# A change to a kernel

A Trainium2 kernel in raw Bass. Each change is traced through the code before it is run; then its result is given, and at the end why.

## The inputs

The reference program's inputs, by name, type and shape:

~~~text
x: float32 [4, 1024, 1024]
fside_BxSxS_0: float32 [4, 1024, 1024]
cond_512: float32 [4, 256]
L0_cond_w: float32 [1024]
L0_cond_u: float32 [1024]
L0_ffn_weight: float32 [1024, 1024]
L0_ffn_bias: float32 [1024]
~~~

## The kernel

This version passes the check below.

~~~python
from contextlib import ExitStack
import concourse.bass as bass
from concourse import mybir
from concourse.alu_op_type import AluOpType as ALU
P = 128
F32 = mybir.dt.float32
F16 = mybir.dt.float16
BF16 = mybir.dt.bfloat16
ACT = mybir.ActivationFunctionType
AX = mybir.AxisListType
E30 = 10686474581524.463
CAP = 30.0
DEN_MIN = 1e-8
LN_BIAS = 2.0 ** -60
S_MIN = 2.0 ** -40
HI_SCALE = 2.0 ** -4
LO_GAIN = 2.0 ** 14
SIGN = 0.5
TINY = 2.0 ** -126
TINY_GAIN = 2.0 ** 24
SEED = 2
def bi_wkv_binary_ffn(nc, x, k, cond, w, u, weight, bias, out):
    B, T, C = x.shape
    CT = C // P
    TT = T // P
    H = 512
    NH = T // H
    TH = H // P
    N = B * CT
    LAG = CT + 1
    TD = cond.shape[1]
    LAST = N - CT
    NO = 4
    SOON = N - 6
    NX = 3
    NV = 3
    PLAIN = range(TT // 2 + 1, TT)
    assert T == C and NH == 2 and CT == 8 and N == 32
    MORE = {19: 23, 20: 26, 21: 28, 22: 30, 23: 32, 24: 32, 25: 36, 26: 39, 27: 42, 28: 45}
    def made(n):
        return 0 if n < LAG else 2 * LAST if n > N - 4 else MORE.get(n, 2 * (n - LAG + 1))
    CLEARED = {9: 0, 23: 32, 25: 35, 26: 38, 27: 41, 28: 44, 29: 47}
    def cleared(n):
        if n < LAG or n >= N - 2:
            return 0 if n < LAG else 2 * LAST
        return CLEARED.get(n, made(n) if made(n) == made(n - 1) else made(n) - 1)
    copied = {u - 1: n for n in range(N) for u in range(cleared(n - 1), cleared(n))}
    copied[2 * LAST - 1] = N - 2
    copied[4 * CT - 1] = LAST
    copied[4 * CT + 1] = LAST + 2
    added = []
    for m in range(LAST):
        n = copied[2 * m + 1] + 1
        while added.count(n) >= (2 if n >= LAST else 1) or added and n < added[-1]:
            n += 1
        added.append(n)
    assert added[-1] < N
    def turns(n):
        return n < SOON and (n % 3 == 0 or n == CT)
    def hurried(n):
        return 2 <= n < LAST and turns(n - 1)
    def put_off(n):
        return 0 < n < CT and turns(n)
    def summed(n):
        return [m for m in range(LAST) if added[m] == n]
    def tile_of(a, n):
        return a.rearrange("b (q p) (c f) -> b c p q f", p=P, f=P)[n // CT, n % CT]
    with ExitStack() as ctx:
        def sb(name, shape, dt=F32):
            return ctx.enter_context(nc.sbuf_tensor(name, shape, dt))
        def ps(name, shape, dt=F32):
            return ctx.enter_context(nc.psum_tensor(name, shape, dt))
        def sem(name):
            return ctx.enter_context(nc.semaphore(name))
        k_nat = [sb(f"k_nat{p}", [P, TT, P]) for p in range(2)]
        x_nat = [sb(f"x_nat{p}", [P, TT, P]) for p in range(NX)]
        terms = sb("terms", [P, 2 + NV, T])
        ek = [terms[:, p, :] for p in range(2)]
        ekv = [terms[:, 2 + p, :] for p in range(NV)]
        euk = [sb(f"euk{p}", [P, T]) for p in range(2)]
        own = [sb(f"own{p}", [P, T]) for p in range(2)]
        rec = [sb(f"rec{p}", [P, T]) for p in range(2)]
        wkv = [sb(f"wkv{p}", [P, T]) for p in range(2)]
        y_fm = [sb(f"y_fm{p}", [P, T]) for p in range(2)]
        o_nat = [sb(f"o_nat{p}", [P, TT, P]) for p in range(NO)]
        x_end = sb("x_end", [P, TT - 2, C])
        orow = sb("orow", [P, C])
        y_start = sb("y_start", [P, 2])
        acts = sb("acts", [P, 2, 2 * CT, T], F16)
        sgn = sb("sgn", [P, CT, C], F16)
        w_nat = y_fm
        junk = o_nat[2][:, :, :].rearrange("p q f -> p (q f)")
        park = [acts[:, 0, i, :].bitcast(F32) for i in range(CT)]
        s_nat = [o_nat[p][:, 0:TT // 2, :].rearrange("p q f -> p (q f)").bitcast(F16) for p in range(2)]
        ident = sb("ident", [P, P])
        ident16 = sb("ident16", [P, P], F16)
        rows = x_end[0:3 * CT, 0, 0:P]
        wub = sb("wub", [P, 3 * CT])
        cond4 = x_end[0:B, 1, 0:TD]
        csum = sb("csum", [B, 1])
        ecs = sb("ecs", [P, B])
        tf1 = sb("tf1", [P, B])
        tf = sb("tf", [P, B])
        half = sb("half", [P, B])
        gain = sb("gain", [P, B])
        ew = sb("ew", [P, CT])
        eew = sb("eew", [P, CT])
        dec = sb("dec", [P, N])
        onem = sb("onem", [P, N])
        scl = sb("scl", [P, N])
        back = sb("back", [P, N])
        ucol = sb("ucol", [P, N])
        bcol = sb("bcol", [P, N])
        asum = sb("asum", [P, CT])
        oscale = sb("oscale", [P, N])
        lnb = sb("lnb", [P, 1])
        tiny = sb("tiny", [P, 1])
        cap = sb("cap", [P, 1])
        lscl = sb("lscl", [P, N])
        iscl = sb("iscl", [P, N])
        capped = sb("capped", [P, N])
        kT = ps("kT", [P, T])
        sT = ps("sT", [P, T])
        prod = ps("prod", [P, NH, H])
        yT = ps("yT", [P, TH, P])
        cols = ps("cols", [P, H])
        cols_ps = cols[:, 0:2 * N].rearrange("p (a n) -> p a n", a=2)
        dec_ps, back_ps = cols_ps[:, 0, :], cols_ps[:, 1, :]
        wT = prod[:, 0, :].bitcast(F16).rearrange("p (c f) -> p c f", c=CT)
        wub_ps = yT[:, :, :].rearrange("p q f -> p (q f)")[:, 0:3 * CT]
        csum_ps = prod[:, 1, 0:B]
        s_par, s_cond, s_id, s_rows, s_wub, s_csum, s_every, s_ew, s_eew, s_ecs, s_const, s_ucol, s_dve, s_osc, s_gain = (
            sem(a) for a in ("s_par", "s_cond", "s_id", "s_rows", "s_wub", "s_csum", "s_every", "s_ew", "s_eew", "s_ecs",
                             "s_const", "s_ucol", "s_dve", "s_osc", "s_gain"))
        k_in, w_in, num_in = ([sem(f"{a}{p}") for p in range(2)] for a in ("k_in", "w_in", "num_in"))
        x_in = [sem(f"x_in{p}") for p in range(NX)]
        k_first = [sem(f"k_first{i}") for i in range(NH)]
        s_head, s_scl, s_lscl, s_capped = (sem(a) for a in ("s_head", "s_scl", "s_lscl", "s_capped"))
        o_out = [sem(f"o_out{p}") for p in range(NO)]
        x_out = [sem(f"x_out{b}") for b in range(B - 1)]
        t_in = {j: sem(f"t_in{j}") for j in PLAIN}
        t_out = [sem(f"t_out{q}") for q in range(TT)]
        b_in = [sem(f"b_in{q}") for q in range(TT)]
        s_tail, s_plain, s_soon = sem("s_tail"), sem("s_plain"), sem("s_soon")
        st = {a: sem("d_" + a) for a in (
            "kT", "below", "expE", "expU", "sig", "sT", "clamp", "val", "own", "Fd", "Fn", "starts", "yd", "yn", "den",
            "ln", "rec", "chk", "two", "inv", "gate", "base", "hi", "hib", "lo",
            "prod", "ev", "yT", "yc", "abs", "sgn", "wT", "wTc", "orow", "orow_sb", "early", "early_sb", "soon", "nat", "weighed", "joined", "scaled", "whole",
            "res", "prior_hi", "prior_hib", "prior_lo", "last_den", "last_ln", "last_rec", "last_chk", "last_inv", "last_gate",
            "last_base", "last_hi", "last_hib", "last_lo")}
        def seed(eng, *steps):
            for a in steps:
                eng.sem_inc(st[a], SEED)
        def done(eng, a, n):
            eng.wait_ge(st[a], n + 1 + SEED)
        def k_landed(eng, n):
            eng.wait_ge(k_in[n % 2], (n - 1 if n % 2 else n - 2) * 8 + 16)
        def landed(eng, sems, n, p):
            eng.wait_ge(sems[p], (n - p) * 8 + 16)
        def x_landed(eng, n):
            eng.wait_ge(x_in[n % NX], n // NX * 16 + 16)
        def flags(n):
            return dict(wt=int(n < CT), nxt=int(n + 1 < N), nxt3=int(n + 3 < N),
                        mid=int(1 <= n), low=int(2 <= n), late=int(LAG <= n))
        def run(step):
            for n in range(N):
                step(n, n % 2, **flags(n))
        yT_flat = yT[:, :, :].rearrange("p q f -> p (q f)")
        bank = [kT[:, 0:H], kT[:, H:T], prod[:, 0, :], yT_flat, prod[:, 1, :], cols[:, :], sT[:, H:T], sT[:, 0:H]]
        park_bank = [prod[:, 0, :], prod[:, 1, :], prod[:, 0, :], yT_flat, prod[:, 1, :], prod[:, 0, :], yT_flat,
                     prod[:, 1, :]]
        def made_in(u):
            return yT_flat if u == 4 * CT else prod[:, u % 2, :]
        def time_half(i):
            return slice(H, T) if i == 0 else slice(0, H)
        def x_of(n):
            return x_end[:, n - SOON, :].rearrange("p (q f) -> p q f", q=TT) if n >= SOON else x_nat[n % NX][:, :, :]
        def o_tail(j):
            if 3 <= j < TT - 2:
                return x_end[:, j - 3, :]
            if j == TT - 1:
                return x_end[:, 3, :]
            a = x_nat[(j + 2) % NX] if j < 3 else k_nat[0]
            return a[:, :, :].rearrange("p q f -> p (q f)")
        def rows_of(j):
            q = (j + TT // 2) % TT
            return slice(q * P, (q + 1) * P)
        def natural(a, j):
            return a[B - 1, rows_of(j), :]
        block = ctx.enter_context(nc.Block())
        @block.sync
        def _(sp):
            for i, a in enumerate((w, u, bias)):
                sp.dma_start(x_end[i * CT:(i + 1) * CT, 0, 0:P], a.rearrange("(c p) -> c p", p=P)).then_inc(s_par, 16)
            sp.dma_start(cond4, cond).then_inc(s_cond, 16)
            sp.wait_ge(s_par, 48)
            sp.wait_ge(s_cond, 16)
            sp.dma_start(k_nat[1][:, :, :], tile_of(k, 1)).then_inc(k_in[1], 16)
            def load_x(n):
                sp.dma_start(x_nat[n % NX][:, :, :], tile_of(x, n)).then_inc(x_in[n % NX], 16)
            def load_tail(j):
                sp.wait_ge(b_in[j], 16)
                sp.dma_start(o_tail(j), natural(out, j)).then_inc(t_in[j], 16)
            def fill(b, q):
                t = slice(q * P, (q + 1) * P)
                sp.dma_start(out[b, t, :], x[b, t, :]).then_inc(x_out[b], 16)
            def fill_last(j):
                sp.dma_start(natural(out, j), natural(x, j)).then_inc(t_out[j], 16)
            load_x(0)
            load_x(1)
            def step(n, p, wt, nxt, nxt3, mid, low, late):
                if wt:
                    done(sp, "sgn", n - 2)
                    done(sp, "abs", n - 2)
                    sp.dma_start(w_nat[p][:, :], weight.rearrange("(o p) i -> o p i", p=P)[n])\
                      .then_inc(w_in[p], 16)
                if n == 0:
                    load_x(2)
                if mid and n + 2 < SOON:
                    done(sp, "sT", n - 1)
                    load_x(n + 2)
                if nxt3:
                    done(sp, "kT", n + 1)
                    sp.dma_start(k_nat[1 - p][:, :, :], tile_of(k, n + 3)).then_inc(k_in[1 - p], 16)
                if 2 <= n < 8:
                    sp.dma_start(x_of(SOON + n - 2), tile_of(x, SOON + n - 2)).then_inc(s_soon, 16)
                if n == N - 2:
                    done(sp, "sT", N - 4)
                    load_tail(5)
                    done(sp, "kT", N - 2)
                    load_tail(6)
                if n == N - 1:
                    done(sp, "sT", N - 3)
                    load_tail(7)
                if 1 <= n <= 3 * TT:
                    fill((n - 1) // TT, (n - 1) % TT)
                if 1 <= n <= TT:
                    fill_last(n - 1)
            run(step)
            for j in PLAIN:
                for h in range(NH):
                    done(sp, "res", 2 * j + h)
                    if j == TT - 1:
                        sp.dma_start(natural(out, j)[:, h * H:(h + 1) * H], o_tail(j)[:, h * H:(h + 1) * H])\
                          .then_inc(s_plain, 16)
                if j < TT - 1:
                    sp.dma_start(natural(out, j), o_tail(j)).then_inc(s_plain, 16)
            sp.wait_ge(s_plain, 16 * len(PLAIN) + 16)
            for p in range(NO):
                sp.wait_ge(o_out[p], 16 * len(range(p, LAST, NO)))
            sp.wait_ge(s_tail, 16 * (TT - len(PLAIN)))
        @block.gpsimd
        def _(pool):
            seed(pool, "chk", "inv", "base", "lo")
            pool.memset(ident[:, :], 1.0).then_inc(s_id, 1)
            pool.wait_ge(s_id, 1)
            pool.affine_select(out=ident[:, :], in_=ident[:, :], compare_op=ALU.is_equal, fill=0.0, base=0,
                               pattern=[[-1, P]], channel_multiplier=1).then_inc(s_id, 1)
            def low_half(n, p):
                done(pool, "hib", n)
                pool.tensor_tensor(acts[:, 1, n % (2 * CT), :], wkv[p][:, :], rec[p][:, :], ALU.subtract)\
                    .then_inc(st["lo"], 1)
            def biases(j):
                pool.wait_ge(t_out[j], 16)
                pool.dma_start(natural(out, j), bias.unsqueeze(0).to_broadcast([P, C]), accum_op=ALU.add)\
                    .then_inc(b_in[j], 16)
            def store(m):
                done(pool, "yc", 2 * m + 1)
                pool.wait_ge(x_out[m // CT], 16 * TT)
                pool.dma_start(tile_of(out, m), o_nat[m % NO][:, :, :], accum_op=ALU.add)\
                    .then_inc(o_out[m % NO], 16)
            def base(n):
                done(pool, "gate", n)
                landed(pool, num_in, n, n % 2)
                pool.tensor_tensor(wkv[n % 2][:, :], wkv[n % 2][:, :], ekv[n % NV], ALU.mult).then_inc(st["base"], 1)
            def step(n, p, wt, nxt, nxt3, mid, low, late):
                W, R = wkv[1 - p][:, :], rec[1 - p][:, :]
                ready = summed(n)
                if low:
                    base(n - 2)
                if n < N - 1 and not hurried(n - 1):
                    for m in ready[0:1]:
                        store(m)
                    ready = ready[1:]
                if 3 <= n < TT + 3:
                    biases(n - 3)
                if mid:
                    done(pool, "rec", n - 1)
                    done(pool, "lo", n - 3)
                    pool.tensor_tensor(W, euk[1 - p][:, :], R, ALU.mult).then_inc(st["chk"], 1)
                if low and not hurried(n):
                    low_half(n - 2, p)
                if mid:
                    done(pool, "two", n - 1)
                    pool.tensor_tensor(W, W, R, ALU.mult).then_inc(st["inv"], 1)
                done(pool, "yn", n)
                pool.dma_start(ekv[n % NV], own[p][:, :], accum_op=ALU.add).then_inc(num_in[p], 16)
                if hurried(n):
                    done(pool, "den", n)
                    low_half(n - 2, p)
                if n == N - 1:
                    base(n - 1)
                for m in ready:
                    store(m)
            run(step)
            def join(i):
                j, o = TT // 2 + i // 2, slice(i % 2 * H, (i % 2 + 1) * H)
                pool.tensor_tensor(park[i], park[i], orow[:, o], ALU.mult).then_inc(st["weighed"], 1)
                pool.wait_ge(st["weighed"], i - 1)
                pool.wait_ge(t_in[j], 16)
                pool.tensor_tensor(o_tail(j)[:, o], o_tail(j)[:, o], park[i], ALU.add).then_inc(st["joined"], 1)
            pool.wait_ge(st["last_base"], 2)
            pool.wait_ge(st["orow_sb"], 1)
            pool.wait_ge(st["early_sb"], CT)
            join(2)
            for j in range(TT - len(PLAIN)):
                join(3 + j)
                done(pool, "res", 2 * j + 1)
                pool.wait_ge(b_in[j], 16)
                pool.dma_start(natural(out, j), o_tail(j), accum_op=ALU.add).then_inc(s_tail, 16)
        @block.tensor
        def _(pe):
            seed(pe, "kT", "sT", "prod", "yT", "wT")
            def turn(dst, src, what, one):
                for q in range(src):
                    ins = pe.transpose(dst(q), what(q), one)
                return ins
            def k_turn(n, p):
                k_landed(pe, n)
                done(pe, "own", n - 1)
                turn(lambda q: kT[:, q * P:(q + 1) * P], TT, lambda q: k_nat[p][:, q, :],
                     ident[:, :]).then_inc(st["kT"], 1)
            def s_turn(n):
                if n < SOON:
                    done(pe, "sig", n)
                else:
                    pe.wait_ge(st["soon"], n - SOON + 1)
                done(pe, "gate", n - 1)
                turn(lambda q: sT[:, q * P:(q + 1) * P], TT, lambda q: x_of(n)[:, q, :],
                     ident[:, :]).then_inc(st["sT"], 1)
            def w_turn(n, p):
                done(pe, "sgn", n)
                done(pe, "wTc", n - 1)
                turn(lambda c: wT[:, c, :], CT, lambda c: s_nat[p][:, c * P:(c + 1) * P],
                     ident16[:, :]).then_inc(st["wT"], 1)
            def product(u, tiles):
                m, h = u // 2, u % 2
                for c in tiles:
                    for part, view in enumerate((sgn[:, :, :], sgn[:, :, :].bitcast(BF16))):
                        ins = pe.matmul(made_in(u), view[:, c, m % CT * P:m % CT * P + P],
                                        acts[:, part, m // CT % 2 * CT + c, h * H:(h + 1) * H],
                                        start=(part == 0 and c == 0), stop=(part == 1 and c == CT - 1))
                return ins
            def part(u, lo, hi):
                done(pe, "lo", u // (2 * CT) * CT + hi - 1)
                product(u, range(lo, hi))
            def rest(u):
                done(pe, "lo", u // (2 * CT) * CT + CT - 1)
                product(u, range(CT - 1, CT)).then_inc(st["prod"], 1)
            def unit(u):
                done(pe, "lo", u // (2 * CT) * CT + CT - 1)
                done(pe, "ev", u - 2)
                product(u, range(CT)).then_inc(st["prod"], 1)
            def turned(u):
                if 0 <= u < 2 * LAST:
                    done(pe, "ev", u)
                    done(pe, "yc", u - 1)
                    turn(lambda q: yT[:, q, :], TH,
                         lambda q: y_fm[u // 2 % 2][:, u % 2 * H + q * P:u % 2 * H + (q + 1) * P],
                         ident[:, :]).then_inc(st["yT"], 1)
            def begun(i):
                done(pe, "lo", N - 6)
                across(TT + i, park_bank[i], range(CT - 5), True, False)
                done(pe, "lo", N - 5)
                across(TT + i, park_bank[i], range(CT - 5, CT - 4), False, True).then_inc(st["early"], 1)
            def across(v, dst, tiles, begin, end):
                for c in tiles:
                    for part, view in enumerate((sgn[:, :, :], sgn[:, :, :].bitcast(BF16))):
                        ins = pe.matmul(dst, acts[:, part, LAST // CT % 2 * CT + c, rows_of(v // 2)],
                                        view[:, c, v % 2 * H:(v % 2 + 1) * H],
                                        start=(begin and part == 0 and c == tiles[0]),
                                        stop=(end and part == 1 and c == tiles[-1]))
                return ins
            pe.wait_ge(s_id, 2)
            pe.wait_ge(s_par, 48)
            pe.transpose(wub_ps, rows, ident[0:3 * CT, 0:3 * CT]).then_inc(s_rows, 1)
            pe.wait_ge(s_csum, 1)
            pe.matmul(csum_ps, csum[:, 0:1].to_broadcast([B, P]), ident[0:B, 0:B], start=True, stop=True)\
              .then_inc(s_every, 1)
            for i in range(NH):
                pe.wait_ge(k_first[i], 16)
                for q in range(i * TH, (i + 1) * TH):
                    ins = pe.transpose(kT[:, q * P:(q + 1) * P], k_nat[0][:, q, :], ident[:, :])
                ins.then_inc(s_head if i == 0 else st["kT"], 1)
            def step(n, p, wt, nxt, nxt3, mid, low, late):
                if n >= N - 2:
                    s_turn(n - 1)
                if n == N - 2:
                    done(pe, "ev", 2 * LAST - 2)
                    begun(0)
                    k_turn(n + 1, 1 - p)
                    turned(2 * LAST - 1)
                    begun(1)
                    pe.wait_ge(st["early_sb"], 1)
                    begun(2)
                    done(pe, "yc", 2 * LAST - 1)
                    begun(3)
                    pe.wait_ge(st["early_sb"], 2)
                    begun(4)
                    pe.wait_ge(st["early_sb"], 3)
                    begun(5)
                if n == N - 1:
                    pe.wait_ge(st["early_sb"], 4)
                    begun(6)
                    pe.wait_ge(st["early_sb"], 5)
                    begun(7)
                if n >= N - 2:
                    return
                units = list(range(made(n - 1), made(n)))
                sooner = N - 6 <= n
                if sooner:
                    s_turn(n - 1)
                first = n % CT == 1 and n >= LAG
                ahead = n == LAST
                split = units[0:3 if n == LAST + 1 else 2] if first else ()
                if mid and not sooner:
                    s_turn(n - 1)
                    k_turn(n + 1, 1 - p)
                if n == 0:
                    k_turn(n + 1, 1 - p)
                if put_off(n - 1):
                    w_turn(n - 1, 1 - p)
                if first and n != LAST + 1:
                    done(pe, "ev", units[0] - 2)
                    part(units[0], 0, CT - 1)
                elif units and not first:
                    unit(units[0])
                if sooner:
                    k_turn(n + 1, 1 - p)
                if ahead:
                    turned(made(n) - 1)
                    for u in (made(n) + 1, made(n) + 2):
                        part(u, 0, CT - 2)
                    done(pe, "yc", made(n) - 1)
                    part(made(n), 0, CT - 2)
                    for u in range(made(n), made(n) + 3):
                        part(u, CT - 2, CT - 1)
                if first and n != LAST + 1:
                    done(pe, "ev", units[1] - 2)
                    part(units[1], 0, CT - 1)
                if first:
                    rest(units[0])
                if n == LAST + 1:
                    rest(units[1])
                    rest(units[2])
                    turned(units[0])
                    unit(units[3])
                    turned(units[1])
                    units = ()
                if n == LAST + 2:
                    turned(units[0] - 2)
                for u in units[0:1]:
                    turned(u - 1)
                for u in units[1:]:
                    if u in split:
                        rest(u)
                    else:
                        unit(u)
                    turned(u - 1)
                if wt and not put_off(n):
                    w_turn(n, p)
                if not wt and not late:
                    done(pe, "wTc", CT - 1)
                    pe.wait_ge(s_osc, 1)
                    turn(lambda c: prod[:, c // TH, c % TH * P:(c % TH + 1) * P], CT,
                         lambda c: oscale[:, LAST + c:LAST + c + 1].to_broadcast([P, P]),
                         ident[:, :]).then_inc(st["orow"], 1)
                    pe.wait_ge(st["orow_sb"], 1)
            run(step)
            done(pe, "own", N - 1)
            done(pe, "lo", N - 4)
            for v in (0, 1):
                across(v, bank[v], range(CT - 3), True, False)
            pe.wait_ge(st["early_sb"], 6)
            across(2, bank[2], range(CT - 3), True, False)
            pe.wait_ge(st["early_sb"], 7)
            across(3, bank[3], range(CT - 3), True, False)
            s_turn(N - 1)
            pe.wait_ge(st["early_sb"], 8)
            across(4, bank[4], range(CT - 3), True, False)
            done(pe, "lo", N - 3)
            for v in range(5):
                across(v, bank[v], range(CT - 3, CT - 2), False, False)
            done(pe, "yd", N - 1)
            across(5, bank[5], range(CT - 2), True, False)
            pe.wait_ge(st["last_gate"], 1)
            across(6, bank[6], range(CT - 2), True, False)
            def ended(v, lo):
                across(v, bank[v % TT], range(lo, CT), v >= TT, True).then_inc(st["nat"], 1)
            pe.wait_ge(st["prior_lo"], 1)
            pe.wait_ge(st["last_lo"], 1)
            for v in range(5):
                ended(v, CT - 2)
            pe.wait_ge(st["last_gate"], 2)
            across(7, bank[7], range(CT - 2), True, False)
            for v in range(5, TT):
                ended(v, CT - 2)
            pe.wait_ge(st["prior_lo"], 2)
            pe.wait_ge(st["last_lo"], 2)
            for v in range(TT, 2 * TT):
                done(pe, "res", v - TT)
                ended(v, CT - 4)
        @block.scalar
        def _(act):
            seed(act, "below", "expE", "expU", "sig", "ln", "rec", "two", "hi", "hib", "ev", "yc", "abs", "sgn", "wTc")
            for i in range(NH):
                act.dma_start(k_nat[0][:, i * TH:(i + 1) * TH, :], tile_of(k, 0)[:, i * TH:(i + 1) * TH, :])\
                   .then_inc(k_first[i], 16)
            act.preload_act_table_set("natural_log_exp_and_others")
            act.wait_ge(s_wub, 1)
            act.activation(ew[:, :], wub[:, 0:CT], ACT.Exp).then_inc(s_ew, 1)
            act.wait_ge(s_ew, 1)
            act.activation(eew[:, :], ew[:, :], ACT.Exp, scale=-1.0).then_inc(s_eew, 1)
            act.wait_ge(s_every, 1)
            act.activation(ecs[:, :], csum_ps, ACT.Exp, scale=-1.0).then_inc(s_ecs, 1)
            def exps(n, p):
                done(act, "kT", n)
                done(act, "den", n - 2)
                act.activation(ek[p], kT[:, :], ACT.Relu, scale=-1.0, bias=cap[:, 0:1]).then_inc(st["below"], 1)
                act.wait_ge(s_capped, 1)
                done(act, "below", n - 1)
                act.activation(ek[p], ek[p], ACT.Exp, scale=-1.0, bias=capped[:, n:n + 1]).then_inc(st["expE"], 1)
                act.activation(euk[p][:, :], kT[:, :], ACT.Exp, bias=ucol[:, n:n + 1])\
                   .then_inc(st["expU"], 1)
            def evac(u):
                m, h = u // 2, u % 2
                act.wait_ge(s_osc, 1)
                done(act, "prod", u)
                if u >= 4:
                    done(act, "yT", u - 4)
                act.activation(y_fm[m % 2][:, h * H:(h + 1) * H], made_in(u), ACT.Identity,
                               scale=oscale[:, m:m + 1], bias=bcol[:, m:m + 1]).then_inc(st["ev"], 1)
            def y_copy(u):
                m, h = u // 2, u % 2
                if h == 0 and m >= NO:
                    act.wait_ge(o_out[m % NO], m // NO * 16)
                done(act, "yT", u)
                act.copy(o_nat[m % NO][:, h * TH:(h + 1) * TH, :], yT[:, :, :]).then_inc(st["yc"], 1)
            def clear(lo, hi):
                for u in range(lo, hi):
                    evac(u)
                    if u >= 1:
                        y_copy(u - 1)
            def inverse(n, p):
                done(act, "den", n)
                done(act, "lo", n - 2)
                act.activation(rec[p][:, :], euk[p][:, :], ACT.Ln, bias=lnb[:, 0:1]).then_inc(st["ln"], 1)
                done(act, "ln", n)
                act.activation(rec[p][:, :], rec[p][:, :], ACT.Exp, scale=-1.0).then_inc(st["rec"], 1)
            def halves(n, p):
                if n >= 2 * CT:
                    done(act, "prod", n // CT * 2 * CT - 2 * CT - 1)
                high = acts[:, 0, n % (2 * CT), :]
                act.mul(high, wkv[p][:, :], 1.0 / LO_GAIN).then_inc(st["hi"], 1)
                done(act, "hi", n)
                act.mul(rec[p][:, :], high, LO_GAIN).then_inc(st["hib"], 1)
            def signs(n, p):
                landed(act, w_in, n, p)
                done(act, "abs", n - 1)
                act.activation(junk, w_nat[p][:, :], ACT.Abs, accum_out=asum[:, n:n + 1])\
                   .then_inc(st["abs"], 1)
                done(act, "wT", n - 2)
                act.activation(s_nat[p], w_nat[p][:, :], ACT.Sign, scale=TINY_GAIN, bias=tiny[:, 0:1])\
                   .then_inc(st["sgn"], 1)
            def turned_signs(n):
                done(act, "wT", n)
                act.mul(sgn[:, :, n * P:(n + 1) * P], wT, SIGN).then_inc(st["wTc"], 1)
            def early_out(i):
                act.wait_ge(st["early"], i + 1)
                act.copy(park[i], park_bank[i]).then_inc(st["early_sb"], 1)
            act.wait_ge(s_const, 4)
            act.wait_ge(s_ucol, 2)
            act.wait_ge(s_head, 1)
            act.activation(ek[0][:, 0:H], kT[:, 0:H], ACT.Exp)
            done(act, "kT", 0)
            act.activation(ek[0][:, H:T], kT[:, H:T], ACT.Exp).then_inc(st["expE"], 1)
            act.activation(euk[0][:, :], kT[:, :], ACT.Exp, bias=ucol[:, 0:1]).then_inc(st["expU"], 1)
            act.dma_start(k_nat[0][:, :, :], tile_of(k, 2)).then_inc(k_in[0], 16)
            act.wait_ge(s_scl, 1)
            act.activation(lscl[:, :], scl[:, :], ACT.Ln).then_inc(s_lscl, 1)
            act.wait_ge(s_lscl, 1)
            act.activation(iscl[:, :], lscl[:, :], ACT.Exp, scale=-1.0).then_inc(s_lscl, 1)
            def step(n, p, wt, nxt, nxt3, mid, low, late):
                if mid:
                    inverse(n - 1, 1 - p)
                if n == LAST + 2:
                    y_copy(4 * CT + 1)
                if n == N - 2:
                    clear(cleared(n - 1), cleared(n))
                if n == N - 1:
                    early_out(4)
                    early_out(5)
                hasty = low and n < LAST and n % 3 == 1
                if hasty:
                    done(act, "base", n - 2)
                    halves(n - 2, p)
                sooner = cleared(n - 1) if n == LAST + 2 else min(made(n - 1), cleared(n - 1) + 1)
                if not wt and not late:
                    done(act, "abs", CT - 1)
                    act.wait_ge(s_gain, 1)
                    for b in range(B):
                        ins = act.activation(oscale[:, b * CT:(b + 1) * CT], asum[:, :], ACT.Identity,
                                             scale=gain[:, b:b + 1])
                    ins.then_inc(s_osc, 1)
                if late and n < N - 2 and not hasty:
                    clear(cleared(n - 1), sooner)
                if low and not hasty:
                    done(act, "base", n - 2)
                    halves(n - 2, p)
                if mid:
                    done(act, "chk", n - 1)
                    act.activation(wkv[1 - p][:, :], wkv[1 - p][:, :], ACT.Copy,
                                   scale=-HI_SCALE * LO_GAIN, bias=2.0 * HI_SCALE * LO_GAIN).then_inc(st["two"], 1)
                if n == LAST:
                    y_copy(4 * CT - 1)
                if late and hasty:
                    clear(cleared(n - 1), sooner)
                if put_off(n - 1):
                    signs(n - 1, 1 - p)
                elif 1 <= n <= CT:
                    turned_signs(n - 1)
                if n == N - 2:
                    early_out(0)
                    y_copy(2 * LAST - 1)
                if n == N - 1:
                    early_out(6)
                    early_out(7)
                if LAST + 1 < n < N - 2:
                    clear(sooner, min(sooner + 1, cleared(n)))
                    sooner += 1
                if nxt:
                    exps(n + 1, 1 - p)
                if n == N - 2:
                    for i in (1, 2, 3):
                        early_out(i)
                if late:
                    later = max(sooner, min(cleared(n), made(n - 1) + 1))
                    if n == LAST + 1:
                        evac(4 * CT)
                        evac(4 * CT + 1)
                        y_copy(4 * CT)
                        evac(4 * CT + 2)
                    elif n < N - 2:
                        clear(sooner, later)
                if put_off(n - 1):
                    turned_signs(n - 1)
                if wt and not put_off(n):
                    signs(n, p)
                if turns(n):
                    if n % 3 == 0:
                        for i in range(n, min(n + 3, SOON)):
                            x_landed(act, i)
                            act.activation(x_of(i), x_of(i), ACT.Sigmoid).then_inc(st["sig"], 1)
                    for i in {CT: (0, 1, 2), CT + 1: (3, 4), CT + 4: (5,)}.get(n, ()):
                        act.wait_ge(s_soon, 16 * (N - SOON))
                        act.activation(x_of(SOON + i), x_of(SOON + i), ACT.Sigmoid).then_inc(st["soon"], 1)
                    act.preload_act_table_set("natural_log_exp_and_others")
                if not wt and not late:
                    act.wait_ge(st["orow"], 1)
                    act.copy(orow[:, 0:H], prod[:, 0, :])
                    act.copy(orow[:, H:C], prod[:, 1, :]).then_inc(st["orow_sb"], 1)
                if late and n < N - 2 and n != LAST + 1:
                    clear(later, cleared(n))
            run(step)
            def last_inverse(i):
                t = time_half(i)
                act.wait_ge(st["last_den"], i + 1)
                act.activation(rec[1][:, t], euk[1][:, t], ACT.Ln, bias=lnb[:, 0:1]).then_inc(st["last_ln"], 1)
                act.wait_ge(st["last_ln"], i + 1)
                act.activation(rec[1][:, t], rec[1][:, t], ACT.Exp, scale=-1.0).then_inc(st["last_rec"], 1)
            def last_halves(i):
                t = time_half(i)
                high = acts[:, 0, (N - 1) % (2 * CT), t]
                act.wait_ge(st["last_base"], i + 1)
                act.mul(high, wkv[1][:, t], 1.0 / LO_GAIN).then_inc(st["last_hi"], 1)
                act.wait_ge(st["last_hi"], i + 1)
                act.mul(rec[1][:, t], high, LO_GAIN).then_inc(st["last_hib"], 1)
            def prior_halves(i):
                t = time_half(i)
                high = acts[:, 0, (N - 2) % (2 * CT), t]
                done(act, "base", N - 2)
                act.mul(high, wkv[0][:, t], 1.0 / LO_GAIN).then_inc(st["prior_hi"], 1)
                act.wait_ge(st["prior_hi"], i + 1)
                act.mul(rec[0][:, t], high, LO_GAIN).then_inc(st["prior_hib"], 1)
            done(act, "lo", N - 3)
            last_inverse(0)
            prior_halves(0)
            last_inverse(1)
            last_halves(0)
            prior_halves(1)
            last_halves(1)
        @block.vector
        def _(dve):
            seed(dve, "clamp", "val", "own", "Fd", "Fn", "starts", "yd", "yn", "den", "gate", "res")
            c = [0]
            def link(ins):
                c[0] += 1
                ins.then_inc(s_dve, 1)
                dve.wait_ge(s_dve, c[0])
            def per_batch(col):
                return col.unsqueeze(1).to_broadcast([P, B, CT])
            dve.wait_ge(s_id, 2)
            dve.tensor_copy(ident16[:, :], ident[:, :]).then_inc(s_const, 1)
            dve.memset(lnb[:, :], LN_BIAS).then_inc(s_const, 1)
            dve.memset(tiny[:, :], TINY).then_inc(s_const, 1)
            dve.memset(cap[:, :], CAP).then_inc(s_const, 1)
            dve.wait_ge(s_cond, 16)
            dve.tensor_reduce(csum[:, :], cond4, AX.X, ALU.add).then_inc(s_csum, 1)
            dve.wait_ge(s_rows, 1)
            dve.tensor_copy(wub[:, :], wub_ps).then_inc(s_wub, 1)
            dve.wait_ge(s_wub, 1)
            dve.tensor_copy(ucol[:, :].rearrange("p (b c) -> p b c", b=B), per_batch(wub[:, CT:2 * CT]))\
               .then_inc(s_ucol, 1)
            dve.tensor_copy(bcol[:, :].rearrange("p (b c) -> p b c", b=B), per_batch(wub[:, 2 * CT:3 * CT]))\
               .then_inc(s_ucol, 1)
            dve.wait_ge(s_ecs, 1)
            link(dve.tensor_scalar(tf1[:, :], ecs[:, :], 1.0, None, ALU.add))
            link(dve.reciprocal(tf[:, :], tf1[:, :]))
            link(dve.tensor_scalar(half[:, :], tf[:, :], 0.5, 0.5, ALU.mult, ALU.add))
            dve.wait_ge(s_eew, 1)
            link(dve.tensor_tensor(dec[:, :].rearrange("p (b c) -> p b c", b=B), per_batch(eew[:, :]),
                                   half[:, :].unsqueeze(2).to_broadcast([P, B, CT]), ALU.mult))
            link(dve.tensor_scalar(onem[:, :], dec[:, :], -1.0, 1.0, ALU.mult, ALU.add))
            link(dve.scalar_tensor_tensor(scl[:, :], dec[:, :], 1.0, onem[:, :], ALU.add, ALU.mult))
            dve.tensor_scalar(scl[:, :], scl[:, :], S_MIN, None, ALU.max).then_inc(s_scl, 1)
            dve.wait_ge(s_scl, 1)
            link(dve.tensor_copy(dec_ps, dec[:, :]))
            link(dve.reciprocal(back[:, :], scl[:, :]))
            def shares():
                link(dve.tensor_tensor(back_ps, back[:, :], dec[:, :], ALU.mult))
                dve.tensor_scalar(gain[:, :], tf[:, :], 0.2 / HI_SCALE / (C * SIGN), 0.8 / HI_SCALE / (C * SIGN),
                                  ALU.mult, ALU.add).then_inc(s_gain, 1)
            def caps():
                dve.wait_ge(s_lscl, 2)
                link(dve.tensor_tensor(iscl[:, :], iscl[:, :], scl[:, :], ALU.mult))
                dve.scalar_tensor_tensor(capped[:, :], iscl[:, :], CAP - 1.0, lscl[:, :], ALU.add, ALU.add)\
                   .then_inc(s_capped, 1)
            def forward(buf, n, kind):
                d = dec_ps[:, n:n + 1].to_broadcast([P, T])
                dve.tensor_tensor_scan(buf, d, buf, 0.0, ALU.mult, ALU.add).then_inc(st["F" + kind], 1)
            def starts(n, p):
                done(dve, "Fd", n)
                done(dve, "Fn", n)
                dve.tensor_tensor(y_start[:, :].unsqueeze(2), terms[:, p:3 + n % NV:2 + n % NV - p, T - 1:T],
                                  back_ps[:, n:n + 1].unsqueeze(1).to_broadcast([P, 2, 1]), ALU.mult)\
                   .then_inc(st["starts"], 1)
            def backward(buf, n, kind):
                d = dec_ps[:, n:n + 1].to_broadcast([P, T])
                i = 0 if kind == "d" else 1
                done(dve, "starts", n)
                dve.tensor_tensor_scan(buf[:, ::-1], d, buf[:, ::-1], y_start[:, i:i + 1], ALU.mult, ALU.add)\
                   .then_inc(st["y" + kind], 1)
            def step(n, p, wt, nxt, nxt3, mid, low, late):
                m = n - LAG
                E, V, U, W = ek[p], ekv[n % NV], euk[p][:, :], wkv[1 - p][:, :]
                done(dve, "expE", n)
                if n == 0:
                    dve.tensor_scalar(E, E, E30, scl[:, 0:1], ALU.min, ALU.mult).then_inc(st["clamp"], 1)
                    shares()
                    done(dve, "clamp", 0)
                done(dve, "base", n - NV)
                done(dve, "expU", n)
                dve.tensor_tensor(V, E, kT[:, :], ALU.mult).then_inc(st["val"], 1)
                if low:
                    landed(dve, num_in, n - 2, p)
                dve.scalar_tensor_tensor(own[p][:, :], U, E30, kT[:, :], ALU.min, ALU.mult)\
                   .then_inc(st["own"], 1)
                if n == 0:
                    caps()
                forward(E, n, "d")
                done(dve, "val", n)
                forward(V, n, "n")
                starts(n, p)
                def gate():
                    done(dve, "inv", n - 1)
                    done(dve, "sT", n - 1)
                    dve.scalar_tensor_tensor(W, W, HI_SCALE * LO_GAIN / DEN_MIN, sT[:, :], ALU.min, ALU.mult)\
                       .then_inc(st["gate"], 1)
                backward(V, n, "n")
                if n == N - 1:
                    gate()
                backward(E, n, "d")
                done(dve, "yd", n)
                if n < N - 1:
                    dve.scalar_tensor_tensor(U, U, E30, E, ALU.min, ALU.add).then_inc(st["den"], 1)
                    if mid:
                        gate()
            run(step)
            S = HI_SCALE * LO_GAIN
            def last_den(i):
                t = time_half(i)
                dve.scalar_tensor_tensor(euk[1][:, t], euk[1][:, t], E30, ek[1][:, t], ALU.min, ALU.add)\
                   .then_inc(st["last_den"], 1)
            def last_refine(i):
                t = time_half(i)
                W, R = wkv[1][:, t], rec[1][:, t]
                dve.wait_ge(st["last_rec"], i + 1)
                dve.scalar_tensor_tensor(W, euk[1][:, t], -S, R, ALU.mult, ALU.mult).then_inc(st["last_chk"], 1)
                dve.wait_ge(st["last_chk"], i + 1)
                dve.scalar_tensor_tensor(W, W, 2.0 * S, R, ALU.add, ALU.mult).then_inc(st["last_inv"], 1)
            def last_gate(i):
                t = time_half(i)
                W = wkv[1][:, t]
                dve.wait_ge(st["last_inv"], i + 1)
                done(dve, "sT", N - 1)
                dve.scalar_tensor_tensor(W, W, S / DEN_MIN, sT[:, t], ALU.min, ALU.mult).then_inc(st["last_gate"], 1)
                dve.wait_ge(st["last_gate"], i + 1)
                landed(dve, num_in, N - 1, 1)
                dve.tensor_tensor(W, W, ekv[(N - 1) % NV][:, t], ALU.mult).then_inc(st["last_base"], 1)
            def prior_lo(i):
                t = time_half(i)
                dve.wait_ge(st["prior_hib"], i + 1)
                dve.tensor_tensor(acts[:, 1, (N - 2) % (2 * CT), t], wkv[0][:, t], rec[0][:, t], ALU.subtract)\
                   .then_inc(st["prior_lo"], 1)
            def last_lo(i):
                t = time_half(i)
                dve.wait_ge(st["last_hib"], i + 1)
                dve.tensor_tensor(acts[:, 1, (N - 1) % (2 * CT), t], wkv[1][:, t], rec[1][:, t], ALU.subtract)\
                   .then_inc(st["last_lo"], 1)
            last_den(0)
            last_den(1)
            last_refine(0)
            last_gate(0)
            prior_lo(0)
            last_refine(1)
            last_lo(0)
            last_gate(1)
            for v in range(2 * TT):
                o = slice(v % 2 * H, (v % 2 + 1) * H)
                dve.wait_ge(st["nat"], v + 1)
                dve.wait_ge(st["orow_sb"], 1)
                if v // 2 in PLAIN:
                    dve.tensor_tensor(bank[v % TT], bank[v % TT], orow[:, o], ALU.mult).then_inc(st["scaled"], 1)
                    dve.wait_ge(st["scaled"], v - 2 * PLAIN[0] + 1)
                    dve.wait_ge(st["joined"], v - 2 * PLAIN[0] + 1)
                    dve.tensor_tensor(o_tail(v // 2)[:, o], bank[v % TT], o_tail(v // 2)[:, o], ALU.add)\
                       .then_inc(st["res"], 1)
                    continue
                if v >= TT:
                    dve.wait_ge(st["early_sb"], CT)
                    dve.tensor_tensor(bank[v % TT], bank[v % TT], park[v - TT], ALU.add).then_inc(st["whole"], 1)
                    dve.wait_ge(st["whole"], v - TT + 1)
                dve.tensor_tensor(o_tail(v // 2)[:, o], bank[v % TT], orow[:, o], ALU.mult).then_inc(st["res"], 1)
                if v == 0:
                    prior_lo(1)
                    last_lo(1)
_INS = ["x", "fside_BxSxS_0", "cond_512", "L0_cond_w", "L0_cond_u", "L0_ffn_weight", "L0_ffn_bias"]
_OUTS = [((4, 1024, 1024), "float32")]
def kernel(**inputs):
    import numpy as _np
    import concourse.bacc as _bacc
    from concourse import mybir as _mybir
    from concourse.bass_utils import run_bass_kernel_spmd as _run
    nc = _bacc.Bacc("TRN2", target_bir_lowering=False, num_devices=1)
    arrays, args = {}, []
    for name in _INS:
        a = _np.ascontiguousarray(inputs[name])
        arrays[f"in_{name}_dram"] = a
        args.append(nc.dram_tensor(f"in_{name}_dram", a.shape, _mybir.dt.from_np(a.dtype), kind="ExternalInput").ap())
    for i, (shape, dtype) in enumerate(_OUTS):
        dt = _mybir.dt.from_np(_np.dtype(dtype))
        args.append(nc.dram_tensor(f"out_{i}_dram", shape, dt, kind="ExternalOutput").ap())
    bi_wkv_binary_ffn(nc, *args)
    r = _run(nc, [arrays], core_ids=[0])
    return r.results[0]["out_0_dram"]
~~~

## The check

Each version is built for the chip and then run in the instruction-level simulator with its race detector on. The run must end, and the outputs must be finite and agree with the reference within bounds. A version can fail by a data race, a semaphore race, a deadlock, NaN or inf, wrong values, a read of memory that it has not written, or a refusal by the build. The simulator fills memory that was never written with NaN and refuses most reads of bytes that still belong to an earlier tile.

## Change 1, to the kernel above

~~~diff
--- before.py
+++ after.py
@@ -591,6 +591,10 @@
             act.wait_ge(s_lscl, 1)
             act.activation(iscl[:, :], lscl[:, :], ACT.Exp, scale=-1.0).then_inc(s_lscl, 1)
             def step(n, p, wt, nxt, nxt3, mid, low, late):
+                sooner = cleared(n - 1) if n == LAST + 2 else min(made(n - 1), cleared(n - 1) + 1)
+                ahead = hurried(n - 1) and not hurried(n) and LAG < n < LAST
+                if ahead:
+                    clear(cleared(n - 1), sooner)
                 if mid:
                     inverse(n - 1, 1 - p)
                 if n == LAST + 2:
@@ -600,11 +604,10 @@
                 if n == N - 1:
                     early_out(4)
                     early_out(5)
-                hasty = low and n < LAST and n % 3 == 1
+                hasty = hurried(n)
                 if hasty:
                     done(act, "base", n - 2)
                     halves(n - 2, p)
-                sooner = cleared(n - 1) if n == LAST + 2 else min(made(n - 1), cleared(n - 1) + 1)
                 if not wt and not late:
                     done(act, "abs", CT - 1)
                     act.wait_ge(s_gain, 1)
@@ -612,7 +615,7 @@
                         ins = act.activation(oscale[:, b * CT:(b + 1) * CT], asum[:, :], ACT.Identity,
                                              scale=gain[:, b:b + 1])
                     ins.then_inc(s_osc, 1)
-                if late and n < N - 2 and not hasty:
+                if late and n < N - 2 and not hasty and not ahead:
                     clear(cleared(n - 1), sooner)
                 if low and not hasty:
                     done(act, "base", n - 2)
~~~

### Trace

1. Hunks, in order.
 - Hunk 1, ScalarE `step`: the `sooner` computation moves to the top. A new `ahead` issues `clear(cleared(n - 1), sooner)` before `inverse(n - 1, ..)`. Touched: `y_fm`, `o_nat`, the prod and yT banks, semaphores `prod`, `yT`, `ev`, `yc`, `o_out`.
 - Hunk 2: `hasty` becomes `hurried(n)`; the old `sooner` line goes.
 - Hunk 3: the usual early `clear` is skipped when `ahead`.

2. Which trips? `hurried(n)` needs 2 <= n < 24 and `turns(n-1)`, so it holds for 4, 7, 10, 13, 16, 19, 22 and also 9 (from `n == CT`). The old `hasty` gave 4, 7, ..., 22, so only n=9 is new. `ahead` (9 < n < 24, previous hurried, this one not) holds for 11, 14, 17, 20, 23; n=10 drops out because it is itself hurried.

3. Does n=9 change work? `cleared(8)=0`, `cleared(9)=0`, `made(8)=0`, so `sooner=0` and both positions of `clear` are empty. `halves(7, 1)` runs once in the hasty arm and is excluded by `low and not hasty`. It still waits `base` 7. With n=7 no `prod` wait applies. The issue sequence is the old one.

4. Is any unit cleared twice or skipped? An `ahead` trip is never hasty, so `late and hasty` does not fire, and hunk 3 suppresses the ordinary call. The later calls start at the same `sooner`. At n=11: `cleared(10)=3`, `made(10)=4`, `sooner=4`, so `evac(3)`, `y_copy(2)` come first, then `later=max(4, min(5,5))=5` gives unit 4. `ev` and `yc` keep ascending order. `sooner` is defined on every trip, and the `LAST + 2` case keeps its value.

5. Can the moved clear wait for something behind `inverse(n-1)`? Trip 11: `evac(3)` waits `prod` 3, and `y_copy(2)` waits `yT` 2, both from PE step 10 (units 2, 3; `unit(2)`, `turned(1)`, `unit(3)`, `turned(2)`). That step needs `gate` 8, `own` 10, `lo` 7, `ev` 2 and `yc` 1. ScalarE step 10 clears units 0 to 2, giving `ev` 2 and `yc` 1. `own` 10 stands before `den` 10 on VectorE and needs `expU` 10 from ScalarE step 9, `base` 7 and `num_in` of 8. `gate` 8 needs `inv` 8, whose `rec` 8 and `two` 8 come from ScalarE step 9. None needs `inverse(10)`; no cycle.

6. Middle and last trips.
 - n=14: unit 9, made in PE step 13; `turned(8)` is issued there.
 - n=17: unit 15, from PE step 16, needing `lo` 7 only.
 - n=20: `cleared(19)=22`, `made(19)=23`; `evac(22)`, `y_copy(21)`. PE step 19 makes 20, 21, 22 and turns 21 last; it needs `ev` 21 and `yc` 20, which ScalarE step 19 supplies (units 19 to 21), and `lo` 15 from GPSIMD step 17.
 - n=23: `cleared(22)=29`, `made(22)=30`; `evac(29)`, `y_copy(28)`. PE step 22 needs `ev` 28, supplied in ScalarE step 22.
 In each case `own(n-1)` and `gate(n-3)` use ScalarE results of step n-2 or earlier. Closed.

7. Could `o_out` block? `y_copy(8)` at n=14 (m=4) waits for store 0. `copied[1]=10`, so `added[0]=11`; that store sits at the end of GPSIMD step 11. ScalarE step 13 already waited `chk` 12, issued in GPSIMD step 13, so store 0 is already issued. `y_copy(14)` at n=17 wants store 3 (step 14), behind `chk` 15 seen in ScalarE step 16. `y_copy(28)` at n=23 wants store 10 (step 21), behind `chk` 21 seen in step 22. Units 3 (m=1) and 22 (copying 21, h=1) have no such wait. Closed.

8. Did the old position lend an order through `den` and `lo`? `evac` reads `made_in(u)` after its own `prod` wait; PE reuses that bank only after `done(pe, "ev", u - 2)`. From u = 4 on, the `y_fm` half is protected by `yT` u-4. `y_copy` reads yT after `yT`, and the next `turned` waits `yc`. `o_nat` reuse is protected by `o_out`; the early `s_nat` aliases were read by PE before later `yT` increments. `oscale` is covered by `s_osc`. No access relied on `inverse`'s waits.

9. Bank collisions: the PSUM page of the Trainium skill says different engines collide within a bank and quadrant. The two prod banks alternate under `ev`, and yT under `yc`. `inverse` touches only SBUF, and its waits on `den` and `lo` go with it; its `rec` operands are disjoint from the moved writes.

10. No fault found. The riskiest move is `y_copy(28)` ahead of `inverse(22)`: its `yT` wait is met by PE step 22's `turned(28)`, which needs nothing later than ScalarE step 22, and its buffer is closed by `act.wait_ge(o_out[m % NO], m // NO * 16)`. Deadlock would be the first failure if a dependence were missed; the forecast is a pass.

Verdict before the run: it passes the check (chance of passing: 93 in 100).

### Result

The version passed the check. It also gave the right result on a Trainium2 chip.

## Why change 1 passed

A near version failed with a data race:

~~~text
PsumBankConflict: PSUM bank conflict (core 0): Activation READ(prod) and the earlier PE WRITE(prod) both use PSUM bank 4, partitions 0-31, and nothing orders them: the earlier instruction is PE instruction #291 and engine Activation is only synchronized with PE instructions through #264.
Prior Instruction I-1145 :  PE Matmult out=[dt.float32@prod_set:[[1024, 128], [1, 512]]] in=[dt.float16@acts_set+2048:[[32768, 128], [1, 512]], dt.float16@sgn_set+2176:[[8192, 128], [1, 128]]] start_tensor_calc=False stop_tensor_calc=False tile_size=(128, 128) tile_position=(0, 0) 
[cut]
~~~

From that version to this one:

~~~diff
--- before.py
+++ after.py
@@ -593,5 +593,5 @@
             def step(n, p, wt, nxt, nxt3, mid, low, late):
                 sooner = cleared(n - 1) if n == LAST + 2 else min(made(n - 1), cleared(n - 1) + 1)
-                ahead = hurried(n - 1) and LAG < n < LAST
+                ahead = hurried(n - 1) and not hurried(n) and LAG < n < LAST
                 if ahead:
                     clear(cleared(n - 1), sooner)
~~~

The moved `clear(cleared(n - 1), sooner)` must not be repeated in its trip. Two other calls take the same range: the ordinary one, shut by `not ahead`, and `if late and hasty: clear(cleared(n - 1), sooner)`, which does not test `ahead`. Only `and not hurried(n)` keeps the latter apart from the moved call.

The near version lacks that term, so its `ahead` differs only at n=10: `turns(8)` and `turns(9)` make both `hurried(9)` and `hurried(10)` true. With `cleared(9)`=0 and `made(9)`=2, `sooner` is 1, so `evac(0)` is issued twice. The first raises `ev` to 3, which is what `done(pe, "ev", u - 2)` wants in `unit(2)`; PE may then overwrite `prod[:, 0, :]`. The second `evac(0)` waits only for `s_osc` and for `prod` of unit 0, both already met, and reads that bank.

The message fits: bank 4 is the first bank of `prod`. Counted in elements, `acts_set+2048` and `sgn_set+2176` give c=2, h=0, m%CT=1, which is `unit(2)`. The Activation instruction is not named, but is likely the second `evac(0)`. The message supplies the rule that nothing orders the pair; the PSUM page says such engines collide in one bank and quadrant. In the passing version each unit is evacuated once, after its own `prod` increment.

The trace in hindsight. Step 4 decided it: an `ahead` trip is never hasty, so the hasty call cannot repeat the range; step 2 had already noted that n=10 drops out because it is itself hurried. The recounted trips 11, 14, 17, 20 and 23 give units 3, 9, 15, 22 and 29, as traced, and stores 0, 3 and 10 are issued before the copies that wait for them. The checker run settles the deadlock doubt of steps 5 to 7 and the ordering doubt of steps 8 and 9 for that run; the right result on the chip is a separate observation. Step 10 named `y_copy(28)` as the riskiest move, while the near version broke at the duplicate that step 4 closed.

To carry over. When a call that evacuates a bank and increments a semaphore is moved under a new condition, check on every trip that no two of its guarded copies fire and that each unit is still evacuated once, especially trips where two consecutive flags are both true; a repeat can read a bank already released to PE.
